# A change to a kernel

A Trainium2 kernel in raw Bass. Each change is traced through the code before it is run; then its result is given, and at the end why.

## The inputs

From the reference program:

~~~python
kernel_name = 'mk_macaron_d1_jaxref_r4_4f53df'
_drawn_inputs = setup_inputs
def setup_inputs(seed: int=0):
    np.random.seed(seed)
    _w = jnp.asarray
    def _L0_attn_setup():
        import jax, jax.numpy as jnp
        import numpy as np
        B, S, D, H, R = (8, 256, 256, 8, 32)
        DH = D // H
        def _lowrank(xh, U, V, b):
            t = jnp.einsum('bshd,hrd->bshr', xh, V)
            return jnp.einsum('bshr,hdr->bshd', t, U) + b
        key = jax.random.key(seed)
        ks = jax.random.split(key, 10)
        p = lambda k, shape: jax.random.normal(k, shape, dtype=jnp.float32) * 0.02
        return {'x': jax.random.normal(ks[0], (B, S, D), dtype=jnp.float32), 'Uq': p(ks[1], (H, DH, R)), 'Vq': p(ks[2], (H, R, DH)), 'bq': p(ks[3], (H, DH)), 'Uk': p(ks[4], (H, DH, R)), 'Vk': p(ks[5], (H, R, DH)), 'bk': p(ks[6], (H, DH)), 'Uv': p(ks[7], (H, DH, R)), 'Vv': p(ks[8], (H, R, DH)), 'bv': p(ks[9], (H, DH))}
    _L0_attn_in = _L0_attn_setup()
    def _L0_ffn_setup():
        import math
        import jax, jax.numpy as jnp
        import numpy as np
        B, T, D = (4, 1024, 256)
        H = 16
        HD = D // H
        CAP = int(1024 * 0.125)
        DFF = int(D * 4 * 2 / 3)
        EPS = 1e-06
        def rmsnorm(x, g):
            return x * jax.lax.rsqrt(jnp.mean(x * x, axis=-1, keepdims=True) + EPS) * g
        key = jax.random.key(seed)
        ks = jax.random.split(key, 9)
        s = lambda k, shape: jax.random.normal(k, shape, jnp.float32) * 0.02
        return {'x': jax.random.normal(ks[0], (B, T, D), jnp.float32), 'w_router': s(ks[1], (D,)), 'W_qkv': s(ks[2], (3 * D, D)), 'W_out': s(ks[3], (D, D)), 'g1': jnp.ones((D,), jnp.float32), 'g2': jnp.ones((D,), jnp.float32), 'W1': s(ks[4], (DFF, D)), 'W2': s(ks[5], (DFF, D)), 'W3': s(ks[6], (D, DFF))}
    _L0_ffn_in = _L0_ffn_setup()
    _d = {'L0_attn_x': _L0_attn_in['x'], 'L0_attn_Uq': _L0_attn_in['Uq'], 'L0_attn_Vq': _L0_attn_in['Vq'], 'L0_attn_bq': _L0_attn_in['bq'], 'L0_attn_Uk': _L0_attn_in['Uk'], 'L0_attn_Vk': _L0_attn_in['Vk'], 'L0_attn_bk': _L0_attn_in['bk'], 'L0_attn_Uv': _L0_attn_in['Uv'], 'L0_attn_Vv': _L0_attn_in['Vv'], 'L0_attn_bv': _L0_attn_in['bv'], 'L0_ffn_w_router': _L0_ffn_in['w_router'], 'L0_ffn_W_qkv': _L0_ffn_in['W_qkv'], 'L0_ffn_W_out': _L0_ffn_in['W_out'], 'L0_ffn_g1': _L0_ffn_in['g1'], 'L0_ffn_g2': _L0_ffn_in['g2'], 'L0_ffn_W1': _L0_ffn_in['W1'], 'L0_ffn_W2': _L0_ffn_in['W2'], 'L0_ffn_W3': _L0_ffn_in['W3']}
    _x0 = _d['L0_attn_x']
    _d['L0_attn_x'] = jax.random.normal(jax.random.fold_in(jax.random.key(seed), 1), (8, 2048, 256), dtype=_x0.dtype)
    del _x0
    return _d
def setup_inputs(seed=0):
    import zlib
    import numpy as np
    out = dict(_drawn_inputs(seed))
    spreads = {'L0_ffn_g1': (1.0, 0.6), 'L0_ffn_g2': (1.0, 0.6)}
    factors = {'L0_attn_Uq': 8.0,
     'L0_attn_Vq': 8.0,
     'L0_attn_bq': 8.0,
     'L0_attn_Uk': 8.0,
     'L0_attn_Vk': 8.0,
     'L0_attn_Uv': 8.0,
     'L0_attn_Vv': 8.0,
     'L0_attn_bv': 4.111,
     'L0_ffn_w_router': 8.0,
     'L0_ffn_W_qkv': 8.0,
     'L0_ffn_W_out': 8.0,
     'L0_ffn_W1': 8.0,
     'L0_ffn_W2': 8.0,
     'L0_ffn_W3': 8.0}
    for name, (base, spread) in spreads.items():
        noise = np.random.default_rng([zlib.crc32(name.encode()), seed]).standard_normal(out[name].shape)
        drawn = base * np.exp(spread * noise) if base else spread * noise
        out[name] = jnp.asarray(drawn.astype(out[name].dtype))
    for name, factor in factors.items():
        out[name] = (out[name] * factor).astype(out[name].dtype)
    return out
~~~

## The kernel

This version passes the check below. Parts that the changes do not touch are left out, as marked.

~~~python
from contextlib import ExitStack, contextmanager
import concourse.bass as bass
from concourse import mybir
P = 128
F32 = mybir.dt.float32
F32R = mybir.dt.float32r
U32 = mybir.dt.uint32
I32 = mybir.dt.int32
ALU = mybir.AluOpType
ACT = mybir.ActivationFunctionType
AX = mybir.AxisListType
B, S, D = 8, 2048, 256
T = S // P
H, DH = 8, 32
HG = P // DH
NG = H // HG
CAP = 128
FH, FD = 16, 16
DFF = 682
DFF_HALF = DFF // 2
DFF_TILES = (DFF + P - 1) // P
LN_EPS = 1e-5
RMS_EPS = 1e-6
LOWEST = -3.0e38
class Chain:
    def __init__(self, engine, semaphore, base=0):
        self.engine, self.semaphore, self.base, self.n = engine, semaphore, base, 0
    def step(self, instruction):
        self.n += 1
        instruction.then_inc(self.semaphore, 1)
        self.engine.wait_ge(self.semaphore, self.base + self.n)
        return instruction
@contextmanager
def cleared_semaphores(nc):
    used = []
# ... lines 36 to 234 stand in the diff
        self.tile = ctx.enter_context(nc.sbuf_tensor(f"{tag}_tile", [P, B, T, D], F32))
        self.affine = ctx.enter_context(nc.sbuf_tensor(f"{tag}_affine", [P, 2, B, T], F32))
    def turn(self, nc, b, t):
        return nc.scalar.activation(self.tile[:, b, t, :], self.tile[:, b, t, :], ACT.Identity,
                                    scale=self.affine[:, 0, b, t:t + 1], bias=self.affine[:, 1, b, t:t + 1])
    def store(self, queue, b, half):
        first = b * S + half * S // 2
# ... lines 242 to 250 stand in the diff
            return ctx.enter_context(nc.sbuf_tensor(f"{tag}_{name}", shape, dt))
        def sem(name):
            handle = nc.alloc_semaphore(f"{tag}_{name}")
            used.append(handle)
            return handle
        w = sb("w", [P, D])
        wsum = sb("wsum", [P, 1])
        stats = sb("stats", [P, B, T, 6])
        sm = sb("small", [P, 14, B, T])
# ... lines 260 to 265 stand in the diff
        pt = ctx.enter_context(nc.psum_tensor(f"{tag}_pt", [P, P], F32))
# ... lines 267 to 273 stand in the diff
        std_ready = sem("std_ready")
        id_ready = sem("id_ready")
        affine_done = sem("affine_done")
        products_done = sem("products_done")
        pool_products_done = sem("pool_products_done")
        act_sums_done = sem("act_sums_done")
        scores_done = sem("scores_done")
        transposed = sem("transposed")
        sT_done = sem("sT_done")
        s_out = sem("s_out")
        SHARED = B * len(POOL_TILES)
        block = ctx.enter_context(nc.Block())
        @block.sync
        def _(sp):
            def load(b, half):
                first = b * S + half * S // 2
# ... lines 290 to 317 stand in the diff
            own = Chain(dve, own_done)
            own.step(nc.vector.reduce_sum(wsum[:], w[:], AX.X))
            dve.wait_ge(w_copied, 1)
            tt = nc.vector.tensor_tensor
# ... lines 322 to 328 stand in the diff
                        continue
                    if n >= 4:
                        dve.wait_ge(products_done, n - 3)
                    nc.vector.tensor_tensor_reduce(out=junk[:, n % 4, :], in0=pw[:, 0:D], in1=rows.tile[:, b, t, :],
                                                   scale=1.0, scalar=0.0, op0=ALU.mult, op1=ALU.add,
                                                   accum_out=sm[:, 11, b, t:t + 1]).then_inc(products_done, 1)
                    n += 1
            dve.wait_ge(stats_done, B * T)
            me, m2e, mo, m2o = (stats[:, :, :, m] for m in (1, 2, 4, 5))
            v = [sm[:, n] for n in range(14)]
            own.step(tt(v[1], me, mo, ALU.subtract))
            own.step(tt(v[2], m2e, m2o, ALU.add))
            own.step(tt(v[0], me, mo, ALU.add))
            own.step(nc.vector.scalar_tensor_tensor(v[3], v[1], 0.25, v[1], ALU.mult, ALU.mult))
            own.step(nc.vector.tensor_scalar(v[4], v[2], 1.0 / D, LN_EPS, ALU.mult, ALU.add))
            tt(v[5], v[3], v[4], ALU.add).then_inc(var_ready, 1)
            dve.wait_ge(std_ready, 1)
            own.step(nc.vector.reciprocal(v[7], v[6]))
# ... lines 347 to 351 left out
            own.step(nc.vector.tensor_scalar(v[13], v[10], wsum[:], None, ALU.mult))
            dve.wait_ge(products_done, n)
            dve.wait_ge(act_sums_done, SHARED)
            own.step(tt(v[12], v[11], v[9], ALU.mult))
            tt(v[12], v[12], v[13], ALU.subtract).then_inc(scores_done, 1)
            nc.vector.tensor_scalar(rows.affine[:, 0], v[9], 0.5, 1.0, ALU.mult, ALU.add).then_inc(affine_done, 1)
            nc.vector.tensor_scalar(rows.affine[:, 1], v[10], -0.5, None, ALU.mult).then_inc(affine_done, 1)
            dve.wait_ge(affine_done, 2)
        @block.scalar
        def _(act):
            act.wait_ge(w_in, 16)
            nc.scalar.copy(pw[:, 0:D], w[:]).then_inc(w_copied, 1)
            n = 0
            for b in range(B):
                for t in POOL_TILES:
                    act.wait_ge(pool_products_done, n + 1)
                    if n >= 4:
                        act.wait_ge(act_sums_done, n - 3)
                    nc.scalar.activation(act_junk[:, n % 4, :], prod[:, n % NPROD], ACT.Identity,
                                         accum_out=sm[:, 11, b, t:t + 1]).then_inc(act_sums_done, 1)
                    n += 1
            act.wait_ge(var_ready, 1)
            nc.scalar.activation(sm[:, 6], sm[:, 5], ACT.Sqrt).then_inc(std_ready, 1)
            act.wait_ge(transposed, 1)
            nc.scalar.copy(sT[:], pt[:]).then_inc(sT_done, 1)
            act.wait_ge(sT_done, 1)
            act.dma_start(scores, sT[:]).then_inc(s_out, 16)
            act.wait_ge(s_out, 16)
        @block.tensor
        def _(pe):
            pe.wait_ge(id_ready, 2)
            pe.wait_ge(scores_done, 1)
            nc.tensor.transpose(pt[:], sm[:, 12].rearrange("p b t -> p (b t)"), ident[:]).then_inc(transposed, 1)
class FfnWeights:
    COUNT = 8 * 16
    def __init__(self, nc, tag, ctx, w_qkvT, w_outT, g1, g2, w1T, w2T, w3T):
        NC = D // P
        def sb(name, shape):
            return ctx.enter_context(nc.sbuf_tensor(f"{tag}_{name}", shape, F32))
        self.sources = (w_qkvT, w_outT, w1T, w2T, w3T, g1, g2)
        self.tiles = (sb("wqkv", [P, NC, 3 * D]), sb("wout", [P, NC, D]), sb("w1", [P, NC, DFF]),
                      sb("w2", [P, NC, DFF]), sb("w3", [P, DFF_TILES, D]), sb("gain", [P, 2, NC]))
        used = ctx.enter_context(cleared_semaphores(nc))
        self.loaded = nc.alloc_semaphore(f"{tag}_loaded")
        used.append(self.loaded)
    def load(self, queue):
        w_qkvT, w_outT, w1T, w2T, w3T, g1, g2 = self.sources
        wqkv, wout, w1, w2, w3, gain = self.tiles
        full = DFF // P
        queue.dma_start(wqkv[:], w_qkvT.rearrange("(c p) n -> p c n", p=P)).then_inc(self.loaded, 16)
        queue.dma_start(wout[:], w_outT.rearrange("(c p) n -> p c n", p=P)).then_inc(self.loaded, 16)
        queue.dma_start(w1[:], w1T.rearrange("(c p) n -> p c n", p=P)).then_inc(self.loaded, 16)
        queue.dma_start(w2[:], w2T.rearrange("(c p) n -> p c n", p=P)).then_inc(self.loaded, 16)
        queue.dma_start(w3[:, 0:full, :], w3T[0:full * P, :].rearrange("(c p) n -> p c n", p=P)
                        ).then_inc(self.loaded, 16)
        queue.dma_start(w3[0:DFF - full * P, full, :], w3T[full * P:DFF, :]).then_inc(self.loaded, 16)
        queue.dma_start(gain[:, 0, :], g1).then_inc(self.loaded, 16)
        queue.dma_start(gain[:, 1, :], g2).then_inc(self.loaded, 16)
class Factors:
    COUNT = (2 * 3 * H + 3) * 16
    def __init__(self, nc, tag, ctx, lowrank, biases, v_bias):
        def sb(name, shape):
            return ctx.enter_context(nc.sbuf_tensor(f"{tag}_{name}", shape, F32))
        self.sources = (lowrank, biases, v_bias)
        self.tiles = (sb("facV", [P, 3, NG, P]), sb("facU", [P, 3, NG, P]), sb("bias", [P, 2, NG]), sb("vb", [P, D]))
        used = ctx.enter_context(cleared_semaphores(nc))
        self.zeroed = nc.alloc_semaphore(f"{tag}_zeroed")
        self.loaded = nc.alloc_semaphore(f"{tag}_loaded")
        used.extend((self.zeroed, self.loaded))
    def clear(self, engine):
        facV, facU, _, _ = self.tiles
        engine.memset(facV[:], 0.0).then_inc(self.zeroed, 1)
        engine.memset(facU[:], 0.0).then_inc(self.zeroed, 1)
    def load(self, queue):
        lowrank, biases, v_bias = self.sources
        facV, facU, bias, vb = self.tiles
        queue.wait_ge(self.zeroed, 2)
        for n, (u, vt) in enumerate(lowrank):
            for h in range(H):
                r = (h % HG) * DH
                queue.dma_start(facV[r:r + DH, n, h // HG, r:r + DH], vt[h]).then_inc(self.loaded, 16)
                queue.dma_start(facU[r:r + DH, n, h // HG, r:r + DH], u[h]).then_inc(self.loaded, 16)
        for n in range(2):
            queue.dma_start(bias[:, n, :], biases[n]).then_inc(self.loaded, 16)
        queue.dma_start(vb[:], v_bias.partition_broadcast(P)).then_inc(self.loaded, 16)
def pick_tokens(nc, tag, scores, picked, weights, late_rows=None):
    QUARTERS = 4
    Q = B * QUARTERS
    L = S // QUARTERS
    with ExitStack() as ctx:
        used = ctx.enter_context(cleared_semaphores(nc))
        def sb(name, shape, dt=F32):
            return ctx.enter_context(nc.sbuf_tensor(f"{tag}_{name}", shape, dt))
        def sem(name):
            handle = nc.alloc_semaphore(f"{tag}_{name}")
            used.append(handle)
            return handle
# ... lines 449 to 452 left out
        ones = sb("ones", [Q, Q])
        ident = sb("ident", [Q, Q])
# ... lines 455 to 462 left out
        junk = sb("junk", [P, 4, (QUARTERS - 1) * CAP])
        before = sb("before", [P, 2, Q])
# ... lines 465 to 467 left out
        pt = ctx.enter_context(nc.psum_tensor(f"{tag}_pt", [P, 2, Q], F32))
        prow = ctx.enter_context(nc.psum_tensor(f"{tag}_prow", [P, B], F32))
        loaded = sem("loaded")
        own_done = sem("own")
# ... lines 472 to 481 left out
        ordered = sem("ordered")
        picked_done = sem("picked_done")
        y_done = sem("y_done")
        y_out = sem("y_out")
        block = ctx.enter_context(nc.Block())
        @block.sync
        def _(sp):
            sp.dma_start(sc[:], scores.rearrange("(q t) p -> q (t p)", q=Q)).then_inc(loaded, 16)
            weights.load(sp)
            sp.wait_ge(tops_done, 1)
            sp.dma_start(top_dram.rearrange("(q c) -> q c", q=Q), top[:]).then_inc(top_out, 16)
            sp.wait_ge(top_out, 16)
            sp.dma_start(all_top[:].rearrange("p q c -> p (q c)"), top_dram.partition_broadcast(P)
                         ).then_inc(all_top_in, 16)
        @block.gpsimd
        def _(pool):
            nc.gpsimd.memset(ones[:], 1.0).then_inc(consts, 1)
            nc.gpsimd.iota(ints[:, 0:Q], pattern=[[L, Q]], base=0, channel_multiplier=0).then_inc(consts, 1)
            nc.gpsimd.iota(ints[:, Q:2 * Q], pattern=[[0, Q]], base=0, channel_multiplier=1).then_inc(consts, 1)
            nc.gpsimd.iota(ints[:, 2 * Q:2 * Q + CAP], pattern=[[1, CAP]], base=0, channel_multiplier=0
                           ).then_inc(consts, 1)
            pool.wait_ge(consts, 4)
            nc.gpsimd.affine_select(out=ident[:], in_=ones[:], compare_op=ALU.is_equal, fill=0.0, base=0,
                                    pattern=[[-1, Q]], channel_multiplier=1).then_inc(consts, 1)
            nc.gpsimd.tensor_copy(floats[:], ints[:]).then_inc(consts, 1)
        CONSTS = 6
        @block.vector
        def _(dve):
# ... lines 510 to 524 left out
            nc.vector.tensor_tensor(rowT[:], pt[:, 1, :], first_row, ALU.add).then_inc(rows_done, 1)
# ... lines 526 to 528 left out
            for b in range(B):
                first, end = b * QUARTERS, (b + 1) * QUARTERS
                for q in range(first, end):
                    for side, lists, op in ((0, (first, q), ALU.is_ge), (1, (q + 1, end), ALU.is_gt)):
# ... lines 533 to 536 left out
                        nc.vector.tensor_scalar(
                            junk[:, n % 4, 0:(lists[1] - lists[0]) * CAP],
                            all_top[:, lists[0]:lists[1], :].rearrange("p q c -> p (q c)"), topT[:, q:q + 1], None,
                            op, ALU.add, accum_out=before[:, side, q:q + 1]).then_inc(counted, 1)
# ... lines 541 to 545 left out
                nc.vector.tensor_tensor(is_rank[:, first:end, :],
                                        wanted.unsqueeze(1).to_broadcast([P, QUARTERS, CAP]),
                                        rank[:, first:end].unsqueeze(2).to_broadcast([P, QUARTERS, CAP]),
                                        ALU.is_equal).then_inc(is_rank_done, 1)
            dve.wait_ge(ordered, 1)
            nc.vector.tensor_copy(picked, prow[:]).then_inc(picked_done, 1)
            dve.wait_ge(picked_done, 1)
        if late_rows is not None:
            @block.scalar
            def _(act):
                for n in range(2 * late_rows.late):
                    b, part = B - late_rows.late + n // 2, n % 2
                    for t in range(part * T // 2, (part + 1) * T // 2):
                        last = late_rows.turn(nc, b, t)
                    last.then_inc(y_done, 1)
                    act.wait_ge(y_done, n + 1)
                    late_rows.store(act, b, part).then_inc(y_out, 16)
                act.wait_ge(y_out, 2 * late_rows.late * 16)
        @block.tensor
        def _(pe):
            pe.wait_ge(consts, CONSTS)
            pe.wait_ge(tops_done, 1)
            pe.wait_ge(indices_done, 1)
            nc.tensor.transpose(pt[:, 0, :], top[:], ident[:])
            nc.tensor.transpose(pt[:, 1, :], indexf[:], ident[:]).then_inc(transposed, 1)
            pe.wait_ge(rows_done, 1)
            for b in range(B):
                pe.wait_ge(is_rank_done, b + 1)
                for j in range(QUARTERS):
                    q = b * QUARTERS + j
                    last = nc.tensor.matmul(prow[:, b:b + 1], is_rank[:, q, :], rowT[:, q:q + 1], start=(j == 0),
                                            stop=(j == QUARTERS - 1))
            last.then_inc(ordered, 1)
def routed_ffn(nc, tag, x, add, picked, weights, y, factors=None):
    adding = add is not None
    NB = 4
    ROUNDS = B // NB
    NC = D // P
    GH = P // FD
    ATT_SCALE = float(FD) ** -0.5
    DVE_HEADS = 6
    with ExitStack() as ctx:
        used = ctx.enter_context(cleared_semaphores(nc))
        def sb(name, shape, dt=F32):
            return ctx.enter_context(nc.sbuf_tensor(f"{tag}_{name}", shape, dt))
        def sem(name):
            handle = nc.alloc_semaphore(f"{tag}_{name}")
            used.append(handle)
            return handle
# ... lines 595 to 597 left out
        ones = sb("ones", [P, P])
        zeros = sb("zeros", [P, P])
        ident = sb("ident", [P, P])
# ... lines 601 to 606 left out
        stats = sb("stats", [P, B, 6])
        sm = sb("small", [P, ROUNDS, 16, NB])
# ... lines 609 to 629 left out
        x_in = [sem(f"x_in{b}") for b in range(B)]
        rows_ready = sem("rows_ready")
        dve_own = sem("dve_own")
        var_ready = sem("var_ready")
        std_ready = sem("std_ready")
# ... lines 635 to 647 left out
        scores_done = sem("scores_done")
# ... lines 649 to 672 left out
        stats_done = sem("stats_done")
# ... lines 674 to 686 left out
        block = ctx.enter_context(nc.Block())
# ... lines 688 to 732 left out
            def _(sp):
                factors.load(sp)
# ... lines 735 to 1010 left out
def project(nc, tag, x, factors, qk, v_dram):
    with ExitStack() as ctx:
        used = ctx.enter_context(cleared_semaphores(nc))
        def sb(name, shape, dt=F32):
            return ctx.enter_context(nc.sbuf_tensor(f"{tag}_{name}", shape, dt))
        def sem(name):
            handle = nc.alloc_semaphore(f"{tag}_{name}")
            used.append(handle)
            return handle
# ... lines 1020 to 1022 left out
        facV, facU, bias, vb = factors.tiles
        w = sb("w", [P, 3, NG, P])
        ones = sb("ones", [P, P])
        ident = sb("ident", [P, P])
        xb = sb("x", [P, 2, T, D])
        stats = sb("stats", [P, 2, T, 6])
        sm = sb("small", [P, 2, 8, T])
# ... lines 1030 to 1038 left out
        w_copied = sem("w_copied")
        x_in = [sem(f"x_in{k}") for k in range(2)]
        stats_done = sem("stats_done")
        dve_own = sem("dve_own")
        var_ready = sem("var_ready")
        std_ready = sem("std_ready")
        affine_ready = sem("affine_ready")
# ... lines 1046 to 1056 left out
        OWN = 10
        block = ctx.enter_context(nc.Block())
        @block.gpsimd
        def _(pool):
            nc.gpsimd.memset(ones[:], 1.0).then_inc(consts, 1)
            pool.wait_ge(consts, 1)
            nc.gpsimd.affine_select(out=ident[:], in_=ones[:], compare_op=ALU.is_equal, fill=0.0, base=0,
                                    pattern=[[-1, P]], channel_multiplier=1).then_inc(consts, 1)
        @block.sync
        def _(sp):
            def store(i, k, n):
                at = (i * 2 + k) * NQ + n + 1
                tok = slice(n * TQ * P, (n + 1) * TQ * P)
                dst = qk[bass.ds(i * 2 + k, 1)].rearrange("a part g c s -> part c (a g) s")
                sp.wait_ge(hi_done, at * 4)
                sp.dma_start(dst[0, :, :, tok], hi[:, n % NS].bitcast(F32)).then_inc(hi_out[n % NS], 16)
                sp.wait_ge(lo_done, at * 4)
                sp.dma_start(dst[1, :, :, tok], lo[:, n % NS].bitcast(F32)).then_inc(lo_out[n % NS], 16)
                sp.wait_ge(v_copied, at * 2)
                sp.dma_start(v_dram[bass.ds((i * 2 + k) * S + n * TQ * P, TQ * P), :]
                             .rearrange("(t p) d -> p t d", p=P), v[:, n % NS]).then_inc(v_out[n % NS], 16)
            for k in range(2):
                sp.dma_start(xb[:, k], x[k * S:(k + 1) * S, :].rearrange("(t p) d -> p t d", p=P)
                             ).then_inc(x_in[k], 16)
            with sp.Fori(0, B // 2 - 1) as i:
                for k in range(2):
                    for n in range(NQ):
                        store(i, k, n)
            for k in range(2):
                for n in range(NQ):
                    store(B // 2 - 1, k, n)
            for s in (*hi_out, *lo_out, *v_out):
                sp.wait_ge(s, B * NQ // NS * 16)
# ... lines 1090 to 1247 left out
    order, last, bank, after = list(range(RINGS)), {}, {}, {}
# ... lines 1249 to 1266 left out
def attend(nc, tag, qk, v_dram, out):
    UQ = 512
    NU = S // UQ
    NC = S // P
# ... lines 1271 to 1274 left out
    HI_AT = (0, DH, 2 * DH, 3 * DH)
    SHIFT_AT = (3 * DH, 3 * DH, 3 * DH, 2 * DH)
    LAST_ROW = (3 * DH + 1, 3 * DH + 1, 3 * DH + 1, 4 * DH)
# ... lines 1278 to 1296 left out
    with ExitStack() as ctx:
        used = ctx.enter_context(cleared_semaphores(nc))
        def sb(name, shape, dt=F32):
            return ctx.enter_context(nc.sbuf_tensor(f"{tag}_{name}", shape, dt))
        def psum(name, shape):
            return ctx.enter_context(nc.psum_tensor(f"{tag}_{name}", shape, F32))
        def sem(name):
            handle = nc.alloc_semaphore(f"{tag}_{name}")
            used.append(handle)
            return handle
# ... lines 1307 to 1315 left out
        ones = sb("ones", [P, P])
        ident = sb("ident", [P, P])
# ... lines 1318 to 1341 left out
        scores = sem("scores")
# ... lines 1343 to 1355 left out
        block = ctx.enter_context(nc.Block())
        @block.sync
        def _(sp):
# ... lines 1359 to 1377 left out
            def load_v(b, g, half):
                first = half * NC // 2
# ... lines 1380 to 1442 left out
        def _(pool):
            nc.gpsimd.memset(ones[:], 1.0).then_inc(consts, 1)
            pool.wait_ge(consts, 1)
            nc.gpsimd.affine_select(out=ident[:], in_=ones[:], compare_op=ALU.is_equal, fill=0.0, base=0,
                                    pattern=[[-1, P]], channel_multiplier=1).then_inc(consts, 1)
# ... lines 1448 to 1459 left out
            def add(unit, n):
# ... lines 1461 to 1468 left out
                if n == 0:
                    if unit > 1:
                        pool.wait_ge(z_done, unit - 1)
                    first = probs[:, slot(unit, pool_chunks[0])]
                else:
                    pool.wait_ge(pool_added, unit * ADDS + n)
                    first = acc
# ... lines 1476 to 1490 left out
        def _(dve):
# ... lines 1492 to 1494 left out
            def part_max_of(unit, n, first_unit=False):
# ... lines 1496 to 1499 left out
                nc.vector.reduce_max(part_max[:, 0:HG - 1, t, c], ps_max[:, 0:HG - 1], AX.X).then_inc(three_max_done, 1)
                dve.wait_ge(max_copied, unit * FOURS + n + 1)
                nc.vector.reduce_max(part_max[:, HG - 1:HG, t, c], max_copy[:, n % 2:n % 2 + 1], AX.X).then_inc(part_max_done, 1)
# ... lines 1503 to 1546 left out
        def _(act):
            def copy_max(unit, n, first_unit=False):
# ... lines 1549 to 1551 left out
                nc.scalar.copy(max_copy[:, n % 2], ps_max[:, HG - 1]).then_inc(max_copied, 1)
            def row_of_max(unit, first_unit=False):
# ... lines 1554 to 1556 left out
                nc.scalar.copy(max_row[:], ps_s[0:HG * QT, BANK[unit - 1, "m"], 0:P]).then_inc(max_row_done, 1)
# ... lines 1558 to 1562 left out
            def batch(b, first_batch=False, last=False):
                for un in range(BU):
# ... lines 1565 to 1574 left out
                    def copy_acc(n):
# ... lines 1576 to 1578 left out
                        nc.scalar.copy(oT[:], ps_acc[:]).then_inc(oT_done, 1)
                    def copy_z(n):
# ... lines 1581 to 1583 left out
                        nc.scalar.copy(zT[:], ps_close(n - 1)).then_inc(zT_done, 1)
                    for j in range(TILES):
# ... lines 1586 to 1588 left out
                        act.wait_ge(scores, unit * TILES + j + 1)
                        nc.scalar.activation(probs[:, slot(unit, c), h], ps_s[:, BANK[unit, j]], ACT.Exp, scale=SCALE
# ... lines 1591 to 1608 left out
        @block.tensor
        def _(pe):
            def scores_for_max(unit, un, n, first_unit=False):
# ... lines 1612 to 1615 left out
                for h in range(HG):
                    rows = slice(HI_AT[h], HI_AT[h] + DH)
                    last = nc.tensor.matmul(ps_max[:, h], qs[rows, unit % NQB, h, t * P:(t + 1) * P],
                                            ks[rows, un % BU // NU, h, c * 512:(c + 1) * 512], start=True, stop=True)
                last.then_inc(max_scores, 1)
            def after_last(unit, w):
                if AFTER[unit, w] is None:
# ... lines 1623 to 1626 left out
                elif x == "m":
# ... lines 1628 to 1630 left out
            def turn_max(unit):
                pe.wait_ge(neg_max_done, unit + 1)
                nc.tensor.transpose(ps_s[0:HG * QT, BANK[unit - 1, "m"], 0:P], neg_max[:], ident[:]).then_inc(max_turned, 1)
# ... lines 1634 to 1643 left out
            def batch(b, first_batch=False, last=False):
                for un in range(BU):
# ... lines 1646 to 1657 left out
                    def close_z(n, k):
                        after_last(n + 1, "z")
                        pe.wait_ge(pool_added, n * ADDS + ADDS)
                        for h in range(HG):
                            last = nc.tensor.matmul(ps_close(n)[h * DH:(h + 1) * DH, :], ones[:, 0:DH],
                                                    pool_sum[:, k % 2, h], start=True, stop=True)
                        last.then_inc(z_done, 1)
                    def turn_z(n):
                        pe.wait_ge(zT_done, n)
                        for t in range(QT):
                            last = nc.tensor.transpose(ps_close(n - 1)[:, t * P:(t + 1) * P], zT[:, t * P:(t + 1) * P], ident[:])
                        last.then_inc(z_turned, 1)
                    def turn_o(n):
                        pe.wait_ge(rz_done, n)
                        pe.wait_ge(oT_done, n)
                        for t in range(QT):
                            last = nc.tensor.transpose(ps_close(n - 1)[:, t * P:(t + 1) * P], oT[:, t * P:(t + 1) * P], ident[:])
                        last.then_inc(o_turned, 1)
                    def score(j):
                        c, h = divmod(j, HG)
                        rows = slice(0, LAST_ROW[h])
                        after_last(unit, j)
                        nc.tensor.matmul(ps_s[:, BANK[unit, j]], ks[rows, g, h, c * P:(c + 1) * P], qs[rows, unit % NQB, h, :],
                                         start=True, stop=True).then_inc(scores, 1)
# ... lines 1682 to 1694 left out
                    for i in range(NCYC):
# ... lines 1696 to 1704 left out
                        elif carry:
# ... lines 1706 to 1720 left out
                    turn_z(b * BU + BU)
                    turn_o(b * BU + BU)
            batch(0, first_batch=True)
            for b in range(1, B - 1):
                batch(b)
            batch(B - 1, last=True)
def macaron_block(nc, x, qU, qVt, qb, kU, kVt, kb, vU, vVt, vb, w_router, w_qkvT, w_outT, g1, g2, w1T, w2T, w3T,
                  out):
    after_ffn = nc.dram_tensor("after_ffn", [B * S, D], F32).ap()
    attention = nc.dram_tensor("attention", [B * S, D], F32).ap()
    scores = nc.dram_tensor("router_scores", [P, P], F32).ap()
    qk = nc.dram_tensor("qk_parts", [B, 2, 2 * NG, P, S], F32).ap()
    v_dram = nc.dram_tensor("v_tokens", [B * S, D], F32).ap()
    ffn_weights = (w_qkvT, w_outT, g1, g2, w1T, w2T, w3T)
    with nc.sbuf_tensor("picked", [P, B], U32) as picked:
        with ExitStack() as outer:
            factors = Factors(nc, "lr", outer, [(qU, qVt), (kU, kVt), (vU, vVt)], [qb, kb], vb)
            with ExitStack() as ctx:
# ... lines 1739 to 1753 stand in the diff
           L0_ffn_W3):
    import numpy as np
    import concourse.bacc as bacc
    from concourse.bass_utils import run_bass_kernel_spmd
    def columns(a):
        return np.ascontiguousarray(np.asarray(a).reshape(-1, P).T)
    def turned(a):
        return np.ascontiguousarray(np.swapaxes(np.asarray(a), -1, -2))
    arrays = {
        "x": np.ascontiguousarray(np.asarray(L0_attn_x).reshape(B * S, D)),
        "qU": turned(L0_attn_Uq), "qV": np.ascontiguousarray(L0_attn_Vq), "qb": columns(L0_attn_bq),
        "kU": turned(L0_attn_Uk), "kV": np.ascontiguousarray(L0_attn_Vk), "kb": columns(L0_attn_bk),
        "vU": turned(L0_attn_Uv), "vV": np.ascontiguousarray(L0_attn_Vv),
        "vb": np.ascontiguousarray(np.asarray(L0_attn_bv).reshape(D)),
        "w_router": np.ascontiguousarray(L0_ffn_w_router),
        "w_qkvT": turned(L0_ffn_W_qkv), "w_outT": turned(L0_ffn_W_out),
        "g1": columns(L0_ffn_g1), "g2": columns(L0_ffn_g2),
        "w1T": turned(L0_ffn_W1), "w2T": turned(L0_ffn_W2), "w3T": turned(L0_ffn_W3),
    }
    nc = bacc.Bacc("TRN2", target_bir_lowering=False, num_devices=1)
    args = [nc.dram_tensor(f"in_{n}", a.shape, mybir.dt.from_np(a.dtype), kind="ExternalInput").ap()
# ... lines 1775 to 1779 left out
~~~

## The check

Each version is built for the chip and then run in the instruction-level simulator with its race detector on. The run must end, and the outputs must be finite and agree with the reference within bounds. A version can fail by a data race, a semaphore race, a deadlock, NaN or inf, wrong values, a read of memory that it has not written, or a refusal by the build. The simulator fills memory that was never written with NaN and refuses most reads of bytes that still belong to an earlier tile. The race detector takes semaphore waits and drains, with what follows from them, as order. Queue order serves between TensorE's matmuls and transposes, except in the row-tile case below; on another engine it does not order a compute instruction's write after an earlier compute instruction's read, whatever the distance. It also counts as data races, when nothing orders them, two engines on one PSUM bank and 32-partition quadrant, reads included; two matmuls from different row tiles of one tiling mode into one bank and quadrant; and two Pool instructions in which different Q7 cores both read or both write the same 16 partitions, the cores being counted from each operand's start partition. A wait on an engine's compute instruction covers its earlier compute instructions. Most reads of SBUF or PSUM bytes last written under another tensor's name are refused, padding included.

## Change 1, to the kernel above

~~~diff
--- before.py
+++ after.py
@@ -36,199 +36,6 @@
     yield used
     nc.clear_and_free_semaphores(used)
     nc.all_engine_barrier()
-def score_pass(nc, tag, x, add, w_router, y, scores):
-    adding = add is not None
-    TG = T
-    GROUPS = B
-    NBUF = 3
-    ROWS = TG * P
-    HALF = TG // 2
-    OWN = 14
-    with ExitStack() as ctx:
-        used = ctx.enter_context(cleared_semaphores(nc))
-        def sb(name, shape, dt=F32):
-            return ctx.enter_context(nc.sbuf_tensor(f"{tag}_{name}", shape, dt))
-        def sem(name):
-            handle = nc.alloc_semaphore(f"{tag}_{name}")
-            used.append(handle)
-            return handle
-        xb = sb("x", [P, NBUF, TG, D])
-        ab = sb("add", [P, NBUF, TG, D]) if adding else None
-        yb = sb("y", [P, NBUF, TG, D])
-        w = sb("w", [P, D])
-        wsum = sb("wsum", [P, 1])
-        junk = sb("junk", [P, 4, D])
-        stats = sb("stats", [P, NBUF, TG, 6])
-        sm = sb("small", [P, NBUF, 12, TG])
-        sall = sb("sall", [P, GROUPS, TG])
-        sT = sb("sT", [P, P])
-        ones = sb("ones", [P, P])
-        ident = sb("ident", [P, P])
-        pt = ctx.enter_context(nc.psum_tensor(f"{tag}_pt", [P, P], F32))
-        pw = ctx.enter_context(nc.psum_tensor(f"{tag}_pw", [P, 512], F32))
-        w_in = sem("w_in")
-        w_copied = sem("w_copied")
-        x_in = [sem(f"x_in{i}") for i in range(2 * NBUF)]
-        a_in = [sem(f"a_in{i}") for i in range(2 * NBUF)]
-        added = sem("added")
-        dve_own = sem("dve_own")
-        var_ready = sem("var_ready")
-        std_ready = sem("std_ready")
-        affine_ready = sem("affine_ready")
-        products_done = sem("products_done")
-        stats_done = sem("stats_done")
-        y_half_done = sem("y_half_done")
-        y_out = [sem(f"y_out{i}") for i in range(NBUF)]
-        id_ready = sem("id_ready")
-        scores_done = sem("scores_done")
-        transposed = sem("transposed")
-        sT_done = sem("sT_done")
-        s_out = sem("s_out")
-        block = ctx.enter_context(nc.Block())
-        @block.sync
-        def _(sp):
-            def load(b, half):
-                k = b % NBUF
-                rows = slice(b * ROWS + half * HALF * P, b * ROWS + (half + 1) * HALF * P)
-                tiles = slice(half * HALF, (half + 1) * HALF)
-                sp.dma_start(xb[:, k, tiles], x[rows, :].rearrange("(t p) d -> p t d", p=P)).then_inc(x_in[2 * k + half], 16)
-                if adding:
-                    sp.dma_start(ab[:, k, tiles], add[rows, :].rearrange("(t p) d -> p t d", p=P)
-                                 ).then_inc(a_in[2 * k + half], 16)
-            load(0, 0)
-            sp.dma_start(w[:], w_router.partition_broadcast(P)).then_inc(w_in, 16)
-            load(0, 1)
-            for b in range(1, GROUPS):
-                if b >= NBUF:
-                    sp.wait_ge(products_done, (b - NBUF + 1) * TG)
-                    sp.wait_ge(y_half_done, (b - NBUF + 1) * 2)
-                load(b, 0)
-                load(b, 1)
-        @block.gpsimd
-        def _(pool):
-            nc.gpsimd.memset(ones[:], 1.0).then_inc(id_ready, 1)
-            pool.wait_ge(id_ready, 1)
-            nc.gpsimd.affine_select(out=ident[:], in_=ones[:], compare_op=ALU.is_equal, fill=0.0, base=0,
-                                    pattern=[[-1, P]], channel_multiplier=1).then_inc(id_ready, 1)
-            if adding:
-                for b in range(GROUPS):
-                    k = b % NBUF
-                    for q in range(TG // 4):
-                        half = q // (HALF // 4)
-                        pool.wait_ge(x_in[2 * k + half], b // NBUF * 16 + 16)
-                        pool.wait_ge(a_in[2 * k + half], b // NBUF * 16 + 16)
-                        t4 = slice(4 * q, 4 * q + 4)
-                        nc.gpsimd.tensor_tensor(xb[:, k, t4], xb[:, k, t4], ab[:, k, t4], ALU.add).then_inc(added, 1)
-        @block.vector
-        def _(dve):
-            dve.wait_ge(w_in, 16)
-            nc.vector.reduce_sum(wsum[:], w[:], AX.X).then_inc(dve_own, 1)
-            dve.wait_ge(w_copied, 1)
-            def affine_step(b, n):
-                k = b % NBUF
-                own = b * OWN + 1
-                v = [sm[:, k, m, :] for m in range(12)]
-                me, m2e, mo, m2o = (stats[:, k, :, m] for m in (1, 2, 4, 5))
-                if n == 0:
-                    dve.wait_ge(stats_done, (b + 1) * TG)
-                    nc.vector.tensor_tensor(v[0], me, mo, ALU.add).then_inc(dve_own, 1)
-                elif n == 1:
-                    nc.vector.tensor_tensor(v[1], me, mo, ALU.subtract).then_inc(dve_own, 1)
-                elif n == 2:
-                    nc.vector.tensor_tensor(v[2], m2e, m2o, ALU.add).then_inc(dve_own, 1)
-                elif n == 3:
-                    dve.wait_ge(dve_own, own + 2)
-                    nc.vector.scalar_tensor_tensor(v[3], v[1], 0.25, v[1], ALU.mult, ALU.mult).then_inc(dve_own, 1)
-                elif n == 4:
-                    dve.wait_ge(dve_own, own + 3)
-                    nc.vector.tensor_scalar(v[4], v[2], 1.0 / D, LN_EPS, ALU.mult, ALU.add).then_inc(dve_own, 1)
-                elif n == 5:
-                    dve.wait_ge(dve_own, own + 5)
-                    nc.vector.tensor_tensor(v[5], v[3], v[4], ALU.add).then_inc(var_ready, 1)
-                elif n == 6:
-                    dve.wait_ge(std_ready, b + 1)
-                    nc.vector.reciprocal(v[7], v[6]).then_inc(dve_own, 1)
-                elif n == 7:
-                    dve.wait_ge(dve_own, own + 6)
-                    nc.vector.tensor_tensor(v[8], v[7], v[7], ALU.mult).then_inc(dve_own, 1)
-                elif n == 8:
-                    dve.wait_ge(dve_own, own + 7)
-                    nc.vector.tensor_tensor(v[8], v[8], v[5], ALU.mult).then_inc(dve_own, 1)
-                elif n == 9:
-                    dve.wait_ge(dve_own, own + 8)
-                    nc.vector.tensor_scalar(v[8], v[8], -0.5, 1.5, ALU.mult, ALU.add).then_inc(dve_own, 1)
-                elif n == 10:
-                    dve.wait_ge(dve_own, own + 9)
-                    nc.vector.tensor_tensor(v[9], v[7], v[8], ALU.mult).then_inc(dve_own, 1)
-                elif n == 11:
-                    dve.wait_ge(dve_own, own + 10)
-                    nc.vector.scalar_tensor_tensor(v[10], v[0], 0.5, v[9], ALU.mult, ALU.mult).then_inc(dve_own, 1)
-                elif n == 12:
-                    dve.wait_ge(dve_own, own + 11)
-                    nc.vector.tensor_scalar(v[0], v[9], 0.5, 1.0, ALU.mult, ALU.add).then_inc(dve_own, 1)
-                elif n == 13:
-                    dve.wait_ge(dve_own, own + 12)
-                    nc.vector.tensor_scalar(v[1], v[10], -0.5, None, ALU.mult).then_inc(affine_ready, 1)
-                elif n == 14:
-                    dve.wait_ge(products_done, (b + 1) * TG)
-                    nc.vector.tensor_tensor(v[2], v[11], v[9], ALU.mult).then_inc(dve_own, 1)
-                elif n == 15:
-                    dve.wait_ge(dve_own, own + 13)
-                    nc.vector.tensor_scalar(v[3], v[10], wsum[:], None, ALU.mult).then_inc(dve_own, 1)
-                elif n == 16:
-                    dve.wait_ge(dve_own, own + 14)
-                    nc.vector.tensor_tensor(sall[:, b, :], v[2], v[3], ALU.subtract).then_inc(scores_done, 1)
-            for b in range(GROUPS):
-                k = b % NBUF
-                for t in range(TG):
-                    if adding and t % 4 == 0:
-                        dve.wait_ge(added, b * (TG // 4) + t // 4 + 1)
-                    elif not adding and t % HALF == 0:
-                        dve.wait_ge(x_in[2 * k + t // HALF], b // NBUF * 16 + 16)
-                    nc.vector.bn_stats(stats[:, k, t, :], xb[:, k, t, :]).then_inc(stats_done, 1)
-                    if b > 0:
-                        affine_step(b - 1, 2 * t)
-                    if b > 0 or t >= 4:
-                        dve.wait_ge(products_done, b * TG + t - 3)
-                    nc.vector.tensor_tensor_reduce(out=junk[:, t % 4, :], in0=pw[:, 0:D], in1=xb[:, k, t, :],
-                                                   scale=1.0, scalar=0.0, op0=ALU.mult, op1=ALU.add,
-                                                   accum_out=sm[:, k, 11, t:t + 1]).then_inc(products_done, 1)
-                    if b > 0:
-                        affine_step(b - 1, 2 * t + 1)
-            for n in range(17):
-                affine_step(GROUPS - 1, n)
-        @block.scalar
-        def _(act):
-            act.wait_ge(w_in, 16)
-            nc.scalar.copy(pw[:, 0:D], w[:]).then_inc(w_copied, 1)
-            for b in range(GROUPS):
-                k = b % NBUF
-                act.wait_ge(var_ready, b + 1)
-                nc.scalar.activation(sm[:, k, 6, :], sm[:, k, 5, :], ACT.Sqrt).then_inc(std_ready, 1)
-                act.wait_ge(affine_ready, b + 1)
-                if b >= NBUF:
-                    act.wait_ge(y_out[k], b // NBUF * 32)
-                for half in range(2):
-                    for t in range(half * HALF, half * HALF + HALF):
-                        last = nc.scalar.activation(yb[:, k, t, :], xb[:, k, t, :], ACT.Identity,
-                                                    scale=sm[:, k, 0, t:t + 1], bias=sm[:, k, 1, t:t + 1])
-                    last.then_inc(y_half_done, 1)
-                    act.wait_ge(y_half_done, 2 * b + half + 1)
-                    rows = slice(b * ROWS + half * HALF * P, b * ROWS + (half + 1) * HALF * P)
-                    act.dma_start(y[rows, :].rearrange("(t p) d -> p t d", p=P),
-                                  yb[:, k, half * HALF:half * HALF + HALF]).then_inc(y_out[k], 16)
-            act.wait_ge(transposed, 1)
-            nc.scalar.copy(sT[:], pt[:]).then_inc(sT_done, 1)
-            act.wait_ge(sT_done, 1)
-            act.dma_start(scores, sT[:]).then_inc(s_out, 16)
-            act.wait_ge(s_out, 16)
-            for k in range(NBUF):
-                act.wait_ge(y_out[k], 32 * len(range(k, GROUPS, NBUF)))
-        @block.tensor
-        def _(pe):
-            pe.wait_ge(id_ready, 2)
-            pe.wait_ge(scores_done, GROUPS)
-            nc.tensor.transpose(pt[:], sall[:].rearrange("p b t -> p (b t)"), ident[:]).then_inc(transposed, 1)
 class Rows:
     def __init__(self, nc, tag, ctx, y, late):
         self.y, self.late = y, late
@@ -242,9 +49,13 @@
         tiles = slice(half * T // 2, (half + 1) * T // 2)
         return queue.dma_start(self.y[first:first + S // 2, :].rearrange("(t p) d -> p t d", p=P),
                                self.tile[:, b, tiles])
-def score_input(nc, tag, x, w_router, rows, scores):
+def score_rows(nc, tag, x, add, w_router, rows, scores):
     NPROD = 4
-    POOL_TILES = (2, 5, 8, 11, 14)
+    PIECE = 4
+    PIECES = T // PIECE
+    NADD = 6
+    adding = add is not None
+    POOL_TILES = (2, 6, 10, 14) if adding else (2, 5, 8, 11, 14)
     with ExitStack() as ctx:
         used = ctx.enter_context(cleared_semaphores(nc))
         def sb(name, shape, dt=F32):
@@ -260,6 +71,7 @@
         junk = sb("junk", [P, 4, D])
         act_junk = sb("act_junk", [P, 4, D])
         prod = sb("prod", [P, NPROD, D])
+        addend = sb("addend", [P, NADD, PIECE, D]) if adding else None
         sT = sb("sT", [P, P])
         ones = sb("ones", [P, P])
         ident = sb("ident", [P, P])
@@ -267,7 +79,9 @@
         pw = ctx.enter_context(nc.psum_tensor(f"{tag}_pw", [P, 512], F32))
         w_in = sem("w_in")
         w_copied = sem("w_copied")
-        x_in = [sem(f"x_in{n}") for n in range(2 * B)]
+        x_in = [] if adding else [sem(f"x_in{n}") for n in range(2 * B)]
+        both_in = [sem(f"both_in{k}") for k in range(NADD)] if adding else []
+        added = sem("added")
         own_done = sem("own")
         stats_done = sem("stats_done")
         var_ready = sem("var_ready")
@@ -290,28 +104,60 @@
                 sp.dma_start(rows.tile[:, b, half * T // 2:(half + 1) * T // 2],
                              x[first:first + S // 2, :].rearrange("(t p) d -> p t d", p=P)
                              ).then_inc(x_in[2 * b + half], 16)
-            load(0, 0)
+            def load_both(n):
+                k = n % NADD
+                first = n * PIECE * P
+                tiles = slice(n % PIECES * PIECE, (n % PIECES + 1) * PIECE)
+                sp.dma_start(rows.tile[:, n // PIECES, tiles],
+                             x[first:first + PIECE * P, :].rearrange("(t p) d -> p t d", p=P)).then_inc(both_in[k], 16)
+                if n >= NADD:
+                    sp.wait_ge(added, n - NADD + 1)
+                sp.dma_start(addend[:, k], add[first:first + PIECE * P, :].rearrange("(t p) d -> p t d", p=P)
+                             ).then_inc(both_in[k], 16)
+            if adding:
+                load_both(0)
+            else:
+                load(0, 0)
             sp.dma_start(w[:], w_router.partition_broadcast(P)).then_inc(w_in, 16)
-            load(0, 1)
-            for b in range(1, B):
-                load(b, 0)
-                load(b, 1)
+            if adding:
+                for n in range(1, B * PIECES):
+                    load_both(n)
+            else:
+                load(0, 1)
+                for b in range(1, B):
+                    load(b, 0)
+                    load(b, 1)
         @block.gpsimd
         def _(pool):
             nc.gpsimd.memset(ones[:], 1.0).then_inc(id_ready, 1)
             pool.wait_ge(id_ready, 1)
             nc.gpsimd.affine_select(out=ident[:], in_=ones[:], compare_op=ALU.is_equal, fill=0.0, base=0,
                                     pattern=[[-1, P]], channel_multiplier=1).then_inc(id_ready, 1)
-            pool.wait_ge(w_in, 16)
-            n = 0
-            for b in range(B):
-                for t in POOL_TILES:
+            def product(n):
+                b, t = n // len(POOL_TILES), POOL_TILES[n % len(POOL_TILES)]
+                if adding:
+                    pool.wait_ge(added, n + 1)
+                else:
                     pool.wait_ge(x_in[2 * b + t // (T // 2)], 16)
-                    if n >= NPROD:
-                        pool.wait_ge(act_sums_done, n - NPROD + 1)
-                    nc.gpsimd.tensor_tensor(prod[:, n % NPROD], rows.tile[:, b, t, :], w[:], ALU.mult
-                                            ).then_inc(pool_products_done, 1)
-                    n += 1
+                if n >= NPROD:
+                    pool.wait_ge(act_sums_done, n - NPROD + 1)
+                nc.gpsimd.tensor_tensor(prod[:, n % NPROD], rows.tile[:, b, t, :], w[:], ALU.mult
+                                        ).then_inc(pool_products_done, 1)
+            if adding:
+                for n in range(B * PIECES):
+                    tiles = slice(n % PIECES * PIECE, (n % PIECES + 1) * PIECE)
+                    pool.wait_ge(both_in[n % NADD], n // NADD * 32 + 32)
+                    nc.gpsimd.tensor_tensor(rows.tile[:, n // PIECES, tiles], rows.tile[:, n // PIECES, tiles],
+                                            addend[:, n % NADD], ALU.add).then_inc(added, 1)
+                    if n == 1:
+                        pool.wait_ge(w_in, 16)
+                    if n >= 1:
+                        product(n - 1)
+                product(B * PIECES - 1)
+            else:
+                pool.wait_ge(w_in, 16)
+                for n in range(SHARED):
+                    product(n)
         @block.vector
         def _(dve):
             dve.wait_ge(w_in, 16)
@@ -322,7 +168,9 @@
             n = 0
             for b in range(B):
                 for t in range(T):
-                    if t % (T // 2) == 0:
+                    if adding and t % PIECE == 0:
+                        dve.wait_ge(added, b * PIECES + t // PIECE + 1)
+                    elif not adding and t % (T // 2) == 0:
                         dve.wait_ge(x_in[2 * b + t // (T // 2)], 16)
                     nc.vector.bn_stats(stats[:, b, t, :], rows.tile[:, b, t, :]).then_inc(stats_done, 1)
                     if t in POOL_TILES:
@@ -1739,15 +1587,17 @@
                 weights = FfnWeights(nc, "w1", ctx, *ffn_weights)
                 with ExitStack() as inner:
                     rows = Rows(nc, "rows1", inner, after_ffn, B)
-                    score_input(nc, "s1", x, w_router, rows, scores)
+                    score_rows(nc, "s1", x, None, w_router, rows, scores)
                     pick_tokens(nc, "t1", scores, picked[:], weights, rows)
                 routed_ffn(nc, "f1", x, None, picked[:], weights, after_ffn, factors)
             project(nc, "pr", after_ffn, factors, qk, v_dram)
         attend(nc, "at", qk, v_dram, attention)
         with ExitStack() as ctx:
             weights = FfnWeights(nc, "w2", ctx, *ffn_weights)
-            score_pass(nc, "s2", after_ffn, attention, w_router, out, scores)
-            pick_tokens(nc, "t2", scores, picked[:], weights)
+            with ExitStack() as inner:
+                rows = Rows(nc, "rows2", inner, out, B)
+                score_rows(nc, "s2", after_ffn, attention, w_router, rows, scores)
+                pick_tokens(nc, "t2", scores, picked[:], weights, rows)
             routed_ffn(nc, "f2", after_ffn, attention, picked[:], weights, out)
 def kernel(L0_attn_x, L0_attn_Uq, L0_attn_Vq, L0_attn_bq, L0_attn_Uk, L0_attn_Vk, L0_attn_bk, L0_attn_Uv, L0_attn_Vv,
            L0_attn_bv, L0_ffn_w_router, L0_ffn_W_qkv, L0_ffn_W_out, L0_ffn_g1, L0_ffn_g2, L0_ffn_W1, L0_ffn_W2,
~~~

### Trace

1. Inventory of the diff, in its order.
- `score_pass` is removed, with its `y_half_done`, `y_out`, `a_in`, `xb`, `ab`, `yb` and `sall`.
- `score_input` becomes `score_rows(nc, tag, x, add, w_router, rows, scores)`, adding `PIECE = 4`, `PIECES = 4`, `NADD = 6` and, when adding, `POOL_TILES = (2, 6, 10, 14)`.
- SBUF buffer `addend` [P, 6, 4, 256] is added in the adding case.
- Semaphores: `x_in` is empty when adding; `both_in[0..5]` and `added` are new.
- SP gains `load_both(n)` for n = 0..31: two DMAs on `both_in[n % 6]`, with a wait on `added` between them.
- Pool gains the in-place add into `rows.tile`, and its product becomes `product(n)`.
- DVE waits on `added` at every fourth tile.
- The caller gives the second pass `Rows(nc, "rows2", inner, out, B)` and hands `rows` to `pick_tokens`.

2. Removed waits. The old store of y went through `yb` with `y_out[k]`. Now `turn` works in place in `rows.tile`, and `pick_tokens` stores it: n = 0..15, b = 8 - 8 + n // 2, part = n % 2. All eight batches and both halves are covered. Each store follows `act.wait_ge(y_done, n + 1)`, and the end waits `y_out` for 256 = 16 stores of 16. The rows of `out` have therefore landed before `routed_ffn` begins. This closes.

3. Space in the second pass, per partition. The rows tile is 8*16*256*4 = 131072 and affine is 1024. The weights are 6144 + 2048 + 5456 + 5456 + 6144 + 16 = 25264. The scratch is w 1024, wsum 4, stats 3072, small 7168, three rings of 4096 = 12288, and sT, ones and ident 1536, which makes 25092. `addend` is 6*4*256*4 = 24576, and picked is 32. The total is 207060. The Trainium skill's SBUF page puts the usable size near 208 KiB, leaving about 5,800 bytes; small padding of wsum, gain, w1 and w2 does not consume that. Factors are closed by then. The second `pick_tokens` holds the same things as the first minus the 7184 bytes of factors, so it also fits.

4. First pass, `add` None. `load` and `x_in` keep their order: load(0,0), w, load(0,1), then the rest. `product(n)` with five tiles gives b = n // 5 and t = POOL_TILES[n % 5] for n = 0..39, and `SHARED` = 40. It is the same sequence as before. `added` is allocated and never touched. This closes.

5. Pool operands when adding. The `tensor_tensor` add takes two SBUF operands [P, 4, 256] and writes SBUF [P, 4, 256] in the same shape, legal for Pool. For n = 0 the tiles are 0..3 of batch 0; for n = 17, batch 4 tiles 4..7; for n = 31, batch 7 tiles 12..15. Source rows `n * 512` to `n * 512 + 511` match b * 2048 + 4 tiles of 128. The destination in `rows.tile` is fresh on every n, so no reuse hazard arises there.

6. Product when adding. Product n is batch n // 4, tile 4*(n % 4) + 2, which lies in piece n. `pool.wait_ge(added, n + 1)` covers add n. Product 0 is issued after add 1 and after `pool.wait_ge(w_in, 16)`. Product 31 comes after the loop. The `prod` ring waits `act_sums_done >= n - 3`. ACT loops over the same `POOL_TILES` for 32 sums. The counts agree with `SHARED` = 32.

7. DVE. For b = 0, t = 0 it waits `added >= 1`; for b = 3, t = 8, `added >= 15`; for b = 7, t = 12, `added >= 32`. These are the right pieces. `bn_stats` and Pool's product only read there. DVE product n skips t in `POOL_TILES`, so columns of `sm[:, 11]` are written either by DVE or by ACT, and both counts are waited before `v[12]`. This closes.

8. Can the loads deadlock? SP at n = 6 issues x6, then waits `added >= 1`. Add 0 needs x0 and a0, both issued already. At n = 31 it waits `added >= 26`, i.e. add 25, whose DMAs were issued at n = 25. Pool can also block in product on `act_sums_done`, which needs only ACT, `w_in` and Pool's own earlier products. There is no cycle.

9. Reuse of `addend`. The DMA of a6 into slot 0 follows `sp.wait_ge(added, n - NADD + 1)` = 1, so add 0 has read the slot. For n = 20 the wait is 15, which is add 14, the slot 2 predecessor. The data slot itself is guarded.

10. Is `both_in` guarded in the same way? In `load_both`, the x DMA with `.then_inc(both_in[k], 16)` stands before the `if n >= NADD` wait. Traced for k = 0: SP issues x0 (+16), a0 (+16), pieces 1 to 5 on other semaphores, then x6 (+16 on `both_in[0]`) with no wait on anything Pool did. Only afterwards does it wait `added >= 1`. Pool's first wait is `pool.wait_ge(both_in[0], 0 // 6 * 32 + 32)` = 32. Three increments of 16 can be outstanding: x0, a0 and x6. The value 32 can be made of x0 + x6, or of part counts from all three, with a0 not landed.

11. Does the queue order x6 behind a0? They are issued on SP in that order. The Trainium skill's DMA page says completion is not FIFO per issuing engine, and that two DMAs in flight sharing one semaphore can pass a wait early because later engine completions fill the count. Within one cycle this is harmless for x0 and a0 alone, since 32 is the sum of both. It is the third, x6, that breaks it. No wait of SP between a0 and x6 closes the question: for n = 1..5 the condition `n >= NADD` is false.

12. A middle trip: n = 12, x12 goes on `both_in[0]` after n = 11's `added >= 6`. Pool's wait for piece 6 is `6 // 6 * 32 + 32` = 64, out of x0, a0, x6, a6 = 64 plus x12 = 80. `added >= 6` covers adds 0..5, not add 6. x12 can fill in for a6 again. The same fault repeats each round, up to x31 on `both_in[1]` beside Pool's wait for piece 25.

13. Weighing. Shapes, space, ring guards and the later stages close. The fault is the wait on `both_in[n % NADD]` that different increments can meet, present on the first wait of the adding pass. If it passed early, Pool would read `addend` before a0 lands, a data race as its consequence; but what the ordering rules meet first is the ambiguous semaphore wait. The forecast is a semaphore race on `both_in` in the second scoring pass.

Verdict before the run: it fails with a semaphore race (chance of passing: 9 in 100).

### Result

The version failed with a semaphore race.

~~~text
SemaphoreRace: SP (I-48785) increments semaphore 103:s2_both_in0 from 32 to 48 and is not ordered after Pool (I-48869)'s wait for it >= 32, which can be met by SP (I-48772) (incremented it to 16), SP (I-48773) (incremented it to 32) and also by SP (I-48773) (incremented it to 32) and this update: on hardware the wait may pass after either.
~~~

## Trying a fix

Step 10 found this fault: the update of `s2_both_in0` from 32 to 48 is x6, Pool's wait for 32 is add 0's, and I-48772 and I-48773 are x0 and a0. The repair must put x6 after that wait, so the existing `added` wait moves ahead of both loads.

~~~diff
--- before.py
+++ after.py
@@ -109,8 +109,8 @@
                 first = n * PIECE * P
                 tiles = slice(n % PIECES * PIECE, (n % PIECES + 1) * PIECE)
+                if n >= NADD:
+                    sp.wait_ge(added, n - NADD + 1)
                 sp.dma_start(rows.tile[:, n // PIECES, tiles],
                              x[first:first + PIECE * P, :].rearrange("(t p) d -> p t d", p=P)).then_inc(both_in[k], 16)
-                if n >= NADD:
-                    sp.wait_ge(added, n - NADD + 1)
                 sp.dma_start(addend[:, k], add[first:first + PIECE * P, :].rearrange("(t p) d -> p t d", p=P)
                              ).then_inc(both_in[k], 16)
~~~

For n >= 6 both loads now follow add n - 6, which itself follows Pool's wait on the same `both_in` slot, so no later increment can meet that wait. Add n - 6 needs only loads already issued, hence no deadlock. Counts and the 207060 bytes stay as they were. What remains is a fault that the race hid, in the second pass's shared tiles or its first use of `rows` in `pick_tokens`; the first pass already exercises most of that code. Chance of passing: 90 in 100.

The patched version passed the check.

The pass confirms that the moved wait removes the race; it was not run on a chip. The patch cures the fault and gives up x loads ahead of a free `addend` slot. "must put x6 after that wait" is too strong: an SP wait on `both_in[k]` for the earlier pair would serve, untried. "needs only loads already issued" omits Pool's earlier products, which from product 4 on wait for ACT's sums; those sums in turn need only earlier products and the load of `w`, so there is still no cycle.

## Why change 1 failed

For a wait for at least a count, an increment not counted is safe when ordered after the wait or after the increments that the wait counted. x6 was ordered after neither. Before the change `score_pass` kept x and a on separate semaphores, and `load` followed the waits on `products_done` and `y_half_done`. On a chip the early pass could let Pool add from `addend` before all of a0 lands. The Trainium skill's DMA page reports such stale reads on trn2 in one test program; this kernel was not run on a chip.

The trace in hindsight. The forecast was right, by the real cause. Step 10 decided it, step 11 ruled out issue order as protection, and step 12 showed the pattern repeating in later rounds. One part of step 10 is false on a chip: 32 cannot be made of a whole x0 and a whole x6 without a0. All three DMAs have 128 partitions outermost and use the same 16 engines, and by that DMA page each engine's increment for x6 lands after its increment for a0. The part counts that step 10 also names are what can meet the wait; the pair in the message is a0 and x6. The recount gives 207060 bytes of about 208 KiB, and 7184 bytes of factors, as written. The patched version passes with the same buffers, which settles for the simulator that the buffers of step 3 fit and, with the wait moved, the deadlock question of step 8. Step 3's fit of the second `pick_tokens` leaned on the first one's, whose buffers are partly left out; the pass settles it too.

To carry over. When DMAs of successive rounds share a semaphore, check that every next-round increment is ordered after the consumer's current wait or after the increments which that wait counts. A slot-free wait gives this order only if it stands before the round's first DMA, not merely before the one whose buffer is reused.
